# A change to a kernel

A Trainium2 kernel in Tile. Each change is traced through the code before it is run; then its result is given, and at the end why.

## The inputs

From the reference program:

~~~python
kernel_name = 'mk_decoder_preln_d2_seqx_r4_07c152'
~~~

The reference program's inputs, by name, type and shape:

~~~text
x: float32 [8, 512, 256]
ctx_1024: float32 [8, 512, 256]
mask_Bx1xSxS2_ik1: int32 [8, 1, 512, 512]
mask_BxS2_bk0: bool [8, 512]
L0_attn_Wq: float32 [256, 256]
L0_attn_Wk: float32 [256, 256]
L0_attn_Wv: float32 [256, 256]
L0_attn_gamma: float32 [1]
L0_xattn_adj: float32 [512, 512]
L0_xattn_Wq: float32 [256, 256]
L0_xattn_bq: float32 [256]
L0_xattn_Wk: float32 [256, 256]
L0_xattn_bk: float32 [256]
L0_xattn_Wv: float32 [256, 256]
L0_xattn_bv: float32 [256]
L0_xattn_Wo: float32 [256, 256]
L0_xattn_bo: float32 [256]
L0_ffn_wqkv: float32 [2, 256, 1536]
L0_ffn_q_scale: float32 [2, 64]
L0_ffn_k_scale: float32 [2, 64]
L0_ffn_wo: float32 [2, 512, 256]
L0_ffn_ln_g: float32 [2, 256]
L0_ffn_ln_b: float32 [2, 256]
L0_ffn_w1: float32 [2, 256, 1364]
L0_ffn_b1: float32 [2, 1364]
L0_ffn_w2: float32 [2, 682, 256]
L0_ffn_b2: float32 [2, 256]
L1_attn_wq: float32 [256, 256]
L1_attn_bq: float32 [256]
L1_attn_wk: float32 [256, 256]
L1_attn_bk: float32 [256]
L1_attn_wv: float32 [256, 256]
L1_attn_bv: float32 [256]
L1_attn_wo: float32 [256, 256]
L1_attn_bo: float32 [256]
L1_xattn_ln_gamma: float32 [256]
L1_xattn_ln_beta: float32 [256]
L1_xattn_Wq: float32 [256, 512]
L1_xattn_Wkv: float32 [256, 1024]
L1_xattn_Wout: float32 [512, 256]
L1_ffn_router_w: float32 [256, 8]
L1_ffn_w1: float32 [8, 256, 1024]
L1_ffn_w2: float32 [8, 1024, 256]
~~~

## The kernel

This version passes the check below. Parts that the changes do not touch are left out, as marked.

~~~python
import heapq
import itertools
from contextlib import ExitStack, contextmanager, nullcontext
import numpy as np
import concourse.bass as bass
import concourse.tile as tile
from concourse import bass_isa, mybir
from concourse.masks import make_identity
F32 = mybir.dt.float32
F32R = mybir.dt.float32r
BF16 = mybir.dt.bfloat16
I32 = mybir.dt.int32
# ... lines 13 to 19 left out
P = 128
B, S, C = 8, 512, 256
NST = S // P
NT = B * NST
# ... lines 24 to 31 left out
NEXP, CAP, FF = 8, 512, 1024
SUM_MIN, SUM_MAX = 1e-15, 1e15
WSLOT = 4352
class Decoder:
    def __init__(self, ctx, tc, t):
# ... lines 37 to 46 left out
        self.ident = self.alloc(self.const, [P, P], F32, "ident")
        make_identity(nc, self.ident)
# ... lines 49 to 55 left out
    def alloc(self, pool, shape, dtype, tag, bufs=None):
        self.n_names += 1
        return pool.tile(shape, dtype, tag=tag, name=f"{tag}_{self.n_names}", bufs=bufs)
# ... lines 59 to 73 left out
        rows, n = src.shape
# ... lines 75 to 78 left out
    def transpose4(self, srcs, tag="tr"):
        ps = self.bank(tag)
        for i, src in enumerate(srcs):
            self.nc.tensor.transpose(ps[:, i * P : (i + 1) * P], src, self.ident)
        return ps
    def rsqrt(self, pool, out, v, tag):
# ... lines 85 to 88 left out
        nc.vector.reciprocal(out, t)
# ... lines 90 to 118 left out
    def transposed_rows(self, pool, rows, tag, bufs=2):
# ... lines 120 to 174 left out
    def heads_out(self, pool, po, sums, n_heads, d, tag):
        nc = self.nc
        n = n_heads * d
        inv = self.alloc(pool, [P, n_heads], F32, tag + "_inv", bufs=2)
        nc.vector.reciprocal(inv, sums)
        o = self.alloc(pool, [P, n], F32, tag + "_o", bufs=2)
        nc.vector.tensor_tensor(
            o.rearrange("p (h d) -> p h d", d=d),
            po[:, :n].rearrange("p (h d) -> p h d", d=d),
            inv.unsqueeze(2).broadcast_to([P, n_heads, d]),
            ALU.mult,
        )
        ps = self.transpose4([o[:, i * P : (i + 1) * P] for i in range(n // P)], "pj")
        oT = self.alloc(pool, [P, n // P, P], F32, tag + "_oT", bufs=2)
        self.evac(oT.rearrange("p a b -> p (a b)"), ps[:, :n])
        return oT
# ... lines 191 to 194 left out
    def stage_self_attention(self, w):
        nc = self.nc
        wq, wk, wv = w
        with self.tc.tile_pool(name="sa", bufs=2) as pool:
            gamma = self.alloc(pool, [P, 1], F32, "gamma", bufs=1)
            nc.sync.dma_start(gamma, self.t["a_gamma"].broadcast_to([P, 1]))
# ... lines 201 to 227 left out
    def self_item(self, pool, b, i, fT, gT, h, xn, gamma):
# ... lines 229 to 239 left out
        def after():
            scale = self.alloc(pool, [P, 1], F32, "sa_scale", bufs=2)
            nc.vector.reciprocal(scale, total)
# ... lines 243 to 316 left out
    def cross_items(self, pool, b, i, qT, kT, v, bias, wo, bo):
# ... lines 318 to 336 left out
        def after():
            oT = self.heads_out(pool, po[0], sums, 16, 16, "xa")
            ps = self.bank("pj")
            nc.tensor.matmul(ps[:, :C], self.ones[:1, :], bo, start=True, stop=False)
            for k in range(2):
                nc.tensor.matmul(ps[:, :C], oT[:, k, :], wo[:, k, :], start=False, stop=(k == 1))
# ... lines 343 to 372 left out
    def local_attention(self, l, y, w):
        nc, t = self.nc, self.t
        wqkv, wo = w
        with self.tc.tile_pool(name="la", bufs=1) as pool:
# ... lines 377 to 389 left out
            for j, n in ((0, "c_qs"), (1, "c_ks")):
                nc.sync.dma_start(scale[:, j, :], t[n][l : l + 1, :].broadcast_to([P, 64]))
# ... lines 392 to 396 left out
            for b in range(B):
# ... lines 398 to 427 left out
                for i in range(NST):
                    q3 = qk[:, i, :].rearrange("p (h d) -> p h d", d=64)
                    nc.vector.tensor_tensor(
                        q3, q3, rn[:, i * 16 : (i + 1) * 16].unsqueeze(2).broadcast_to([P, 16, 64]), ALU.mult
# ... lines 432 to 437 left out
                    cos = tab["cos"][:, i].unsqueeze(2).broadcast_to([P, 2, 8, 64])
                    sin = tab["sin"][:, i].unsqueeze(2).broadcast_to([P, 2, 8, 64])
# ... lines 440 to 450 left out
    def local_items(self, pool, b, i, qkT, v, mask, y, wo):
# ... lines 452 to 472 left out
        def after():
            oT = self.heads_out(pool, po[0], sums, 8, 64, "la")
            ps = self.bank("pj")
            for k in range(4):
                nc.tensor.matmul(ps[:, :C], oT[:, k, :], wo[:, k, :], start=(k == 0), stop=(k == 3))
# ... lines 478 to 584 left out
    def scaled(self, pool, a, c, tag):
# ... lines 586 to 589 left out
        nc.vector.reciprocal(r, s)
        return s, r
    def stage_quantized_attention(self, w):
        nc, t = self.nc, self.t
        with self.tc.tile_pool(name="qa", bufs=1) as pool:
# ... lines 595 to 603 left out
            with self.tc.tile_pool(name="qa1", bufs=2) as tmp:
# ... lines 605 to 610 left out
                for j in range(4):
                    ps_s = self.bank("pj")
                    wi = self.alloc(tmp, [P, 2, C], F32, "qa_wi")
                    for o in range(2):
                        col = slice(2 * j + o, 2 * j + o + 1)
                        diag = self.alloc(tmp, [P, P], F32, "qa_diag")
                        nc.vector.tensor_scalar(diag, self.ident, ws[:, col], None, ALU.mult)
# ... lines 618 to 675 left out
            with self.tc.tile_pool(name="qa2", bufs=2) as tmp:
                for st in range(NST):
                    for tt in range(B):
                        prod = self.alloc(tmp, [P, B, C], F32, "qa_prod")
                        eng = nc.gpsimd if tt % 2 else nc.vector
                        eng.tensor_tensor(
                            prod, k_by_st[:, st],
                            q[:, tt * NST + st, :].unsqueeze(1).broadcast_to([P, B, C]), ALU.mult,
# ... lines 684 to 688 left out
            with self.tc.tile_pool(name="qa3", bufs=1) as tmp:
# ... lines 690 to 692 left out
                nc.vector.reciprocal(pr, ptop)
# ... lines 694 to 698 left out
            with self.tc.tile_pool(name="qa4", bufs=2) as tmp:
                for st in range(NST):
                    for tt in range(B):
                        prod = self.alloc(tmp, [P, B, 16, 16], F32, "qa_prod")
                        eng = nc.gpsimd if tt % 2 else nc.vector
                        eng.tensor_tensor(
                            prod, v_by_st[:, st].rearrange("p s (h d) -> p s h d", d=16),
                            aw[:, st, tt].rearrange("p h s -> p s h").unsqueeze(3).broadcast_to([P, B, 16, 16]),
# ... lines 707 to 711 left out
            with self.tc.tile_pool(name="qa5", bufs=2) as tmp:
# ... lines 713 to 718 left out
                nc.vector.reciprocal(mr, mtop)
# ... lines 720 to 740 left out
    def bias_rows(self, pool, wsc, xs, bias, n):
# ... lines 742 to 745 left out
        nc.vector.reciprocal(brow, bsc[:1, :])
# ... lines 747 to 750 left out
        ps = self.transpose4([xi[:, :P], xi[:, P:]])
# ... lines 752 to 754 left out
    def integer_softmax(self, pool, aw, qs):
# ... lines 756 to 763 left out
        inv = one("is_inv")
        nc.vector.reciprocal(inv, top)
        nc.vector.tensor_scalar(inv, inv, 127.0, None, ALU.mult)
# ... lines 767 to 770 left out
        for st in range(NST):
# ... lines 772 to 775 left out
            rows_bc = rows.unsqueeze(2).broadcast_to([P, n, B])
# ... lines 777 to 779 left out
            nc.vector.tensor_scalar(x, x, inv, MAGIC, ALU.mult, ALU.add)
# ... lines 781 to 803 left out
    def exponential_constants(self, one, top, qs):
# ... lines 805 to 809 left out
        nc.vector.reciprocal(rs, s)
        nc.vector.tensor_tensor(s2, s, s, ALU.mult)
        nc.vector.reciprocal(rs2, s2)
# ... lines 813 to 825 left out
        nc.vector.reciprocal(ix0, x0)
        nc.vector.tensor_scalar(half, ix0, -0.5, -0.5, ALU.mult, ALU.add)
        k16 = one("is_k16")
        nc.vector.reciprocal(k16, ci)
        nc.vector.tensor_scalar(k16, k16, 32767.0 / 2.0**30, None, ALU.mult)
        return dict(floor_x=floor_x, neg_x0=neg_x0, ix0=ix0, half=half, k16=k16, b=bi, c=ci)
    def share_factors(self, pool, rows):
# ... lines 833 to 836 left out
        nc.vector.reciprocal(rows, rows)
# ... lines 838 to 850 left out
    def stage_media_attention(self, w, out):
        nc, t = self.nc, self.t
        wq, wkv, wo = w
        with self.tc.tile_pool(name="ma", bufs=2) as pool:
# ... lines 855 to 861 left out
            for b in range(B):
# ... lines 863 to 867 left out
                nc.sync.dma_start(keys, t["e_mask"][b : b + 1, :].broadcast_to([P, S]))
# ... lines 869 to 905 left out
    def media_items(self, pool, b, i, qT, kT, v, bias, wo):
# ... lines 907 to 925 left out
        def after():
            oT = self.heads_out(pool, po[0], sums, 8, 64, "ma")
            ps = self.bank("pj")
            for k in range(4):
                nc.tensor.matmul(ps[:, :C], oT[:, k, :], wo[:, k, :], start=(k == 0), stop=(k == 3))
# ... lines 931 to 969 left out
    def route(self, pool, slot_in, slot_out, weight):
# ... lines 971 to 996 left out
        top_bc = top.unsqueeze(2).broadcast_to([P, NT, NEXP])
# ... lines 998 to 1001 left out
        nc.vector.reciprocal(gate, gate)
# ... lines 1003 to 1010 left out
        nc.vector.tensor_tensor(hot, e8, which.unsqueeze(2).broadcast_to([P, NT, NEXP]), ALU.is_equal)
# ... lines 1012 to 1061 left out
        rows = self.alloc(pool, [P, NST, C], F32, "ex_rows")
# ... lines 1063 to 1086 left out
class FastDecoder(Decoder):
# ... lines 1088 to 1094 left out
    def __init__(self, ctx, tc, t):
        super().__init__(ctx, tc, t)
        self.sums = self.alloc(self.dram, [self.N_SUMS, 4, S], F32, "sums")
        self.invs = self.alloc(self.dram, [self.N_SUMS, 4, S], F32, "invs")
        self.n_sums = 0
# ... lines 1100 to 1107 left out
    def stage_self_attention(self, w, ahead):
# ... lines 1109 to 1114 left out
        ) as psum:
            gamma = self.alloc(pool, [P, 1], F32, "gamma", bufs=1)
            nc.sync.dma_start(gamma, self.t["a_gamma"].broadcast_to([P, 1]))
            shift = self.alloc(pool, [P, 1], F32, "sa_shift", bufs=1)
            nc.vector.memset(shift, -self.SHIFT)
            inv = self.alloc(pool, [P, NT], F32, "sa_inv", bufs=1)
# ... lines 1121 to 1145 left out
            def turn(b):
                d = held[b]
                d["xnT"] = self.alloc(pool, [P, 2, S], F32, "sa_xnT")
                for c in range(2):
                    ps = bank("pj")
                    for i in range(NST):
                        nc.tensor.transpose(
                            ps[:, i * P : (i + 1) * P], d["xn"][:, i, c * P : (c + 1) * P], self.ident
# ... lines 1154 to 1186 left out
            def weigh(b):
                d = held[b]
                for j in range(NST):
# ... lines 1190 to 1197 left out
                    nc.vector.reciprocal(inv[:, at : at + 1], ps[:, C : C + 1])
                    nc.vector.tensor_tensor(scale, inv[:, at : at + 1], gamma, ALU.mult)
# ... lines 1200 to 1229 left out
            nc.vector.tensor_scalar(ok, inv, 1.0 / self.SHIFTED_MAX, 1.0 / self.SHIFTED_MIN, ALU.max, ALU.min)
            nc.vector.tensor_tensor(ok, ok, inv, ALU.is_equal)
# ... lines 1232 to 1235 left out
        for tag, shape, bufs in tiles:
# ... lines 1237 to 1288 left out
    def stage_cross_attention(self, ahead):
# ... lines 1290 to 1293 left out
        later = Background()
# ... lines 1295 to 1321 left out
        for e in range(2):
            nc.vector.tensor_tensor(
                qb[:, 2 * e : 2 * e + 2], bq, qsc[:, e : e + 1].broadcast_to([P, 2]), ALU.mult
# ... lines 1325 to 1327 left out
        ps = self.pj()
# ... lines 1329 to 1331 left out
        ps = self.pj()
# ... lines 1333 to 1339 left out
        def prepare(b):
            d = held[b] = {"v": v_pad[b % 2]}
            own = (first, second)[b % 2]
            def load():
# ... lines 1344 to 1349 left out
                nc.sync.dma_start(
                    self.slots[b * CAP : (b + 1) * CAP, :].rearrange("(p r) c -> p r c", p=P),
                    empty.unsqueeze(1).broadcast_to([P, CAP // P, self.WIDE]),
# ... lines 1353 to 1364 left out
            def behind():
                nc.gpsimd.tensor_tensor(x, x, bias.unsqueeze(1).broadcast_to([P, NST, C]), ALU.add)
# ... lines 1367 to 1371 left out
            def turn(c):
                ps = self.pj()
                for i in range(NST):
                    nc.tensor.transpose(
                        ps[:, i * P : (i + 1) * P], d["xn"][:, i, c * P : (c + 1) * P], self.ident
# ... lines 1377 to 1420 left out
            yield [Q[1]]
            yield [V[3], M[2]]
            yield []
            yield [M[3]]
        second = None
        for group in prepare(0):
            for thunk in group:
                thunk()
            yield
        yield Ahead.MAIN
        with self.tc.tile_pool(reuse_waits="tile", name="xa", bufs=2) as pool, self.tc.tile_pool(
            reuse_waits="tile", name="xps", bufs=1, space=PSUM
        ) as psum:
            second = pool
            self.pj = lambda: self.alloc(psum, [P, 512], F32, "pj")
            self.reserve(psum, ("pj", [P, 512], 1), ("po", [P, 512], 1), ("sc", [P, 2, 512], 3))
            v_pad.append(padded(1, pool))
            marks = []
            def paced(thunk):
                with self.tc.issue_after(marks[-2]):
                    thunk()
            def scores(n):
                b, rest = divmod(n, 16)
                G, kt = divmod(rest, 4)
                g, e = divmod(G, 2)
                d = held[b]
                d.setdefault("e", {})[rest] = pair = []
                for p in range(2):
                    pair.append(self.alloc(psum, [P, 2, 512], F32, "sc", bufs=3))
                for m in self.together(4):
                    r = (m + 2) % 4
                    rows = slice(32 * r, 32 * r + 32)
                    nc.tensor.matmul(
                        pair[r // 2][:, r % 2, :], d["k"][rows, g, kt * P : (kt + 1) * P], d["q"][rows, e, g, :],
                        start=True, stop=True,
                    )
            def soften(n):
                b, rest = divmod(n, 16)
                kt = rest % 4
                d = held[b]
                for p in range(2):
                    ex = self.alloc(pool, [P, 2, 512], F32, "x_e", bufs=6)
                    nc.scalar.activation(ex, d["e"][rest][p], AF.Exp)
                    nc.vector.tensor_tensor(
                        ex, ex, d["share"][:, kt, :].unsqueeze(1).broadcast_to([P, 2, 512]), ALU.mult
                    )
                    d["e"][rest][p] = ex
                marks.append(self.newest(mybir.EngineType.DVE))
            def weigh(n):
                b, rest = divmod(n, 16)
                G, kt = divmod(rest, 4)
                g, e = divmod(G, 2)
                d = held[b]
                if kt == 0:
                    d["po"] = self.alloc(psum, [P, 512], F32, "po")
                ex = d["e"].pop(rest)
                for m in self.together(4):
                    r = (m + 2) % 4
                    nc.tensor.matmul(
                        d["po"][32 * r : 32 * r + 32, :], d["v"][:, kt, 8 * g + 2 * r + e, :],
                        ex[r // 2][:, r % 2, :], start=(kt == 0), stop=(kt == 3),
                    )
                if kt == 3:
                    o = self.alloc(pool, [P, S], F32, "x_o", bufs=3)
                    nc.scalar.copy(o, d["po"])
                    if e == 0:
                        d["oT", g] = self.alloc(pool, [P, S], F32, "x_oT", bufs=5)
# ... lines 1488 to 1495 stand in the diff
                            for i in range(NST):
                                later.add(3 + i, lambda i=i: project_out(b, i))
                    def divide(rows):
                        for r in range(4):
                            nc.sync.dma_start(wide[at[r], :], rows[r : r + 1, :].broadcast_to([16, S]))
                        if e == 1:
                            later.add(2, multiply)
                    self.inverted(pool, o[0:P:32, :], later, divide)
            def project_out(b, i):
                ps = self.pj()
                for g in range(2):
                    nc.tensor.matmul(
                        ps[:, :C], held[b]["oT", g][:, i * P : (i + 1) * P], wo[:, g, :],
                        start=(g == 0), stop=(g == 1),
                    )
                x = self.x[:, b * NST + i, :]
                nc.vector.tensor_tensor(x, x, ps[:, :C], ALU.add)
                if i == 0:
                    rows = self.x[:, b * NST : (b + 1) * NST, :]
                    held[b]["norm"] = self.ln_pieces(pool, rows, lambda i: rows[:, i, :], "lt_ln")
                means, roots, normals = held[b]["norm"]
                means[i]()
                if i == NST - 1:
                    nc.sync.dma_start(self.away[b], self.x[:, b * NST : (b + 1) * NST, :])
                    for k, root in enumerate(roots):
                        later.add(1 + k, lambda root=root: paced(root))
                    for k, normal in enumerate(normals):
                        later.add(5 + k // 2, lambda normal=normal: paced(normal))
            turns = iter(range(10**6))
            def at_end():
                if next(turns) % 4 == 0:
                    return self.alloc(psum, [P, 512], F32, "pj")
                return self.alloc(psum, [P, 2, 512], F32, "sc", bufs=3)[:, 0, :]
            n = 16 * B
            ready = None
            for i in range(n + 2):
                if i < n:
                    if i % 16 == 0:
                        ready = prepare(i // 16 + 1) if i // 16 + 1 < B else iter(())
                    scores(i)
                    soften(i)
                if i >= 2:
                    weigh(i - 2)
                for thunk in next(ready, ()):
                    if len(marks) > 1:
                        paced(thunk)
                    else:
                        thunk()
                later.tick(2)
                if i == 1:
                    ahead.step()
                if i == n - 14:
                    early.close()
                if i >= n - 13:
                    paced(lambda: ahead.step(2))
                if i == n - 1:
                    self.pj = at_end
            ahead.step(100)
            later.drain()
    def residual(self, pool, b):
        x = self.alloc(pool, [P, NST, C], F32, "lf_x")
        self.nc.sync.dma_start(x, self.away[b])
        return x
    def local_attention(self, l, y, ahead):
        nc, t = self.nc, self.t
        wqkv, wo = self.load_local_attention(l)
        yield
        later = Background()
# ... lines 1564 to 1571 left out
        for j, n in ((0, "c_qs"), (1, "c_ks")):
            nc.sync.dma_start(scale[:, j, :], t[n][l : l + 1, :].broadcast_to([P, 64]))
# ... lines 1574 to 1579 left out
        def turn(b, k):
# ... lines 1581 to 1587 left out
            for i in range(NST):
                nc.tensor.transpose(
                    ps[:, i * P : (i + 1) * P], y[:, b * NST + i, k * P : (k + 1) * P], self.ident
# ... lines 1591 to 1627 left out
        def rotate(b, i, pieces=(0, 1, 2)):
# ... lines 1629 to 1632 left out
            cos = tab["cos"][:, i].unsqueeze(2).broadcast_to([P, 2, 8, 64])
            sin = tab["sin"][:, i].unsqueeze(2).broadcast_to([P, 2, 8, 64])
            if 0 in pieces:
                nc.vector.tensor_tensor(
                    q3, q3, rn.unsqueeze(2).broadcast_to([P, 16, 64]), ALU.mult
# ... lines 1638 to 1646 left out
        def turn_heads(b, i):
            d = held[b]
            for j in range(2):
                ps = self.pj()
                for c in range(4):
                    at = (4 * j + c) * P
                    nc.tensor.transpose(
                        ps[:, c * P : (c + 1) * P], d["rows", i][:, at : at + P], self.ident
# ... lines 1655 to 1682 left out
                [one((p, 2, 2), (r, 3)), one((t, 2))],
                [one((p, 3, 2)), one((t, 3))],
            ]
        second = None
        yield
        for thunks in prepare(0):
            for thunk in thunks:
                thunk()
                yield
        yield Ahead.MAIN
        with self.tc.tile_pool(
            reuse_waits="tile", name="la", bufs=2, side=sides[1]
        ) as pool, self.tc.tile_pool(reuse_waits="tile", name="lps", bufs=1, space=PSUM) as psum:
            second = pool
            self.pj = lambda: self.alloc(psum, [P, 512], F32, "pj", bufs=2)
            one, two = [P, 512], [P, 2, 512]
            if l:
                self.reserve(psum, ("sc", two, 2), ("pj", one, 2), ("po", one, 1), ("sum", one, 1))
            else:
                self.reserve(psum, ("sum", one, 1), ("po", one, 1), ("sc", two, 2), ("pj", one, 2))
            mask = self.alloc(pool, [P, NST, P], F32, "la_mask", bufs=1)
            nc.gpsimd.memset(mask, 1.0)
            for j in range(NST):
                sign = -1 if j % 2 else 1
                nc.gpsimd.affine_select(
                    out=mask[:, j, :], in_=mask[:, j, :], pattern=[[sign, P]], compare_op=ALU.is_ge,
                    fill=0.0, base=0, channel_multiplier=-sign,
                )
            mask = mask.rearrange("p j k -> p (j k)")
            def scores(n):
                b, c = divmod(n, 4)
                d = held[b]
                both = [self.alloc(psum, [P, 2, 512], F32, "sc", bufs=2) for half in range(2)]
                for m in self.together(8):
                    half, jj, r = m // 4, m // 2 % 2, m % 2
                    j = 2 * half + jj
                    to = min((j + 2) * P, S)
                    rows = slice(64 * r, 64 * r + 64)
                    nc.tensor.matmul(
                        both[half][:, r, jj * 256 : jj * 256 + to - j * P],
                        d["qkT"][rows, 4 + c, j * P : (j + 1) * P], d["qkT"][rows, c, j * P : to],
                        start=True, stop=True,
                    )
                for half, ps in enumerate(both):
                    n_cols = 384 if half else 512
                    ex = self.alloc(pool, [P, 2, 512], F32, "la_e", bufs=6)
                    nc.scalar.activation(ex[:, :, :n_cols], ps[:, :, :n_cols], AF.Exp, scale=-1.0)
                    nc.vector.tensor_tensor(
                        ex[:, :, :n_cols], ex[:, :, :n_cols],
                        mask[:, :n_cols].unsqueeze(1).broadcast_to([P, 2, n_cols]), ALU.mult,
                    )
                    d["e", 2 * c + half] = ex
            def over_keys(out, lhsT, ex, half, jj):
                j = 2 * half + jj
                to = min((j + 2) * P, S)
                nc.tensor.matmul(
                    out[:, j * P : to], lhsT(j), ex[:, jj * 256 : jj * 256 + to - j * P],
                    start=(j == 0), stop=(j == 3), skip_group_check=True,
                )
            def weigh(n):
                b, c = divmod(n, 4)
                d = held[b]
                d["po"] = self.alloc(psum, [P, 512], F32, "po")
                for m in self.together(8):
                    half, jj, r = m // 4, m // 2 % 2, m % 2
                    at = 128 * c + 64 * r
                    over_keys(
# ... lines 1750 to 1756 stand in the diff
                ps = self.alloc(psum, [P, 512], F32, "sum")
                for m in self.together(16):
                    hf, jj, r = m // 8, m // 4 % 2, m % 4
                    over_keys(
                        ps[32 * r : 32 * r + 32, :], lambda j: self.ones[:, :32],
                        d["e", 2 * (c - 1 + r // 2) + hf][:, r % 2, :], hf, jj,
                    )
                total = self.alloc(pool, [P, S], F32, "la_total")
                nc.scalar.copy(total, ps)
                def divide(rows):
                    for j in range(2):
                        oT = d["oT", c - 1 + j] = self.alloc(pool, [P, S], F32, "la_oT", bufs=6)
                        self.times_rows(pool, oT, d["o", c - 1 + j], rows[2 * j : 2 * j + 2, :], later)
                    if c == 3:
                        later.add(2, lambda: due.extend((b, i) for i in range(NST)))
                self.inverted(pool, total[0:P:32, :], later, divide)
            def project_out(b, i, ended=False):
                ps = self.pj() if ended else self.alloc(psum, [P, 512], F32, "sum")
                for c in range(4):
                    nc.tensor.matmul(
                        ps[:, :C], held[b]["oT", c][:, i * P : (i + 1) * P], wo[:, c, :],
                        start=(c == 0), stop=(c == 3),
                    )
                yt = y[:, b * NST + i, :]
                with self.tc.high_priority(self.AT_ONCE):
                    nc.vector.tensor_tensor(yt, yt, ps[:, :C], ALU.add)
            n = 8 * B
            ahead.step()
            due = []
            for pair in range(0, n + 2, 2):
                if pair < n:
                    if pair % 8 == 0:
                        ready = prepare(pair // 8 + 1) if pair // 8 + 1 < B else [()] * 8
                    scores(pair // 2)
                if pair >= 2:
                    weigh(pair // 2 - 1)
                for i in (pair, pair + 1):
                    with self.in_turn():
                        later.tick(1)
                    if i < n:
                        for thunk in ready[i % 8]:
                            with self.in_turn():
                                thunk()
                                later.tick(1)
                    if i == pair and due:
                        with self.in_turn():
                            project_out(*due.pop(0))
                    if i == n - 6:
                        early.close()
                    if i > n - 6:
                        with self.in_turn():
                            ahead.step()
            ahead.step(100)
            later.drain()
            for tile in due:
                project_out(*tile, ended=True)
    def local_ffn(self, l, y, ahead):
        nc, t = self.nc, self.t
        w1, w2 = self.load_local_ffn(l)
        last = l == 1
        yield
        with self.tc.tile_pool(
            name="lf", bufs=2, reuse_waits="tile", side="left" if last else "right"
        ) as pool:
            gb = self.alloc(pool, [P, 4], F32, "lf_gb", bufs=1)
            b1 = self.alloc(pool, [P, 2 * NHC - 1], F32, "lf_b1", bufs=1)
# ... lines 1823 to 1888 left out
            def turned(b):
                d = held[b]
                hnT = d["hnT"] = self.alloc(pool, [P, 2, S], F32, "lf_hnT")
                for c in range(2):
                    ps = self.pj()
                    for i in range(NST):
                        nc.tensor.transpose(
                            ps[:, i * P : (i + 1) * P], d["hn"][:, i, c * P : (c + 1) * P], self.ident
# ... lines 1897 to 1991 left out
    def integer_weights(self, pool, w):
# ... lines 1993 to 1999 left out
        ident = tile_("ident", [P, P], BF16)
        nc.vector.tensor_copy(ident, self.ident)
# ... lines 2002 to 2007 left out
        quads = self.ident.rearrange("p (q e d) -> p e q d", q=4, e=2)
        for e in range(2):
            nc.vector.tensor_reduce(even[:, e : e + 1], quads[:, e], AX.XY, ALU.add)
        at = tile_("at", [P, 4])
        spots = self.ident.rearrange("p (i k t) -> p k i t", i=NST, k=4)
# ... lines 2013 to 2024 left out
        with self.tc.tile_pool(reuse_waits="tile", name="qw0", bufs=2) as tmp:
            bias = self.alloc(tmp, [P, 4 * C], F32, "qw_bias", bufs=1)
            for j, n in enumerate(("d_bq", "d_bk", "d_bv", "d_bo")):
                nc.sync.dma_start(bias[:, j * C : (j + 1) * C], t[n].broadcast_to([P, C]))
            for j in range(4):
                ps_s = self.bank("pj")
                wi = self.alloc(tmp, [P, 2, C], F32, "qw_wi")
                for o in range(2):
                    col = slice(2 * j + o, 2 * j + o + 1)
                    diag = self.alloc(tmp, [P, P], F32, "qw_diag")
                    nc.vector.tensor_scalar(diag, self.ident, ws[:, col], None, ALU.mult)
# ... lines 2036 to 2040 left out
                nc.vector.reciprocal(rb[:, j * C : (j + 1) * C], ps_s[:, :C])
# ... lines 2042 to 2057 left out
    def bias_parts(self, out, rb, inv, tag):
        nc, part = self.nc, self.ident[:, :3]
        n = rb.shape[1]
        with self.tc.tile_pool(reuse_waits="tile", name=tag, bufs=1) as tmp:
# ... lines 2062 to 2064 left out
            nc.vector.tensor_scalar(v, rb, inv, MAGIC, ALU.mult, ALU.add)
# ... lines 2066 to 2076 left out
    def stage_quantized_attention(self, w):
        nc, q = self.nc, self.q
        wT, ident, ones, magic = q["wT"], q["ident"], q["ones"], q["magic"]
        tc = self.tc
        with tc.tile_pool(reuse_waits="tile", name="qa", bufs=1) as pool:
# ... lines 2082 to 2096 left out
            ) as psum:
# ... lines 2098 to 2115 left out
                def rows(i):
                    ps = [self.alloc(psum, [P, B, P], BF16, "tr", bufs=2) for c in range(2)]
                    for half in range(2):
# ... lines 2119 to 2130 left out
                        for c in range(2):
                            for j in range(4):
                                nc.tensor.transpose(
                                    ps[c][:, 4 * half + j], xi[:, j, c * P : (c + 1) * P], ident
# ... lines 2135 to 2192 left out
                def value_rows(i, half):
# ... lines 2194 to 2206 left out
                    nc.vector.tensor_tensor(
                        f, ps.rearrange("p a (b c) -> p (a b) c", c=C),
                        vrow.unsqueeze(1).broadcast_to([P, 4, C]), ALU.mult,
# ... lines 2210 to 2224 left out
            ) as psum:
                low = self.alloc(tmp, [P, 16, 4, B], BF16, "qa_low")
                nc.vector.tensor_scalar(
                    low, q["at"].unsqueeze(1).unsqueeze(3).broadcast_to([P, 16, 4, B]), -1.0, self.LOW,
                    ALU.add, ALU.mult,
                )
                for n in range(8):
                    ps = self.alloc(psum, [P, 4, 512], F32, "sc")
                    for r in range(4):
                        nc.tensor.matmul(
                            ps[:, r], ident, low.rearrange("p a b c -> p (a b c)"),
# ... lines 2236 to 2259 left out
            ) as psum:
# ... lines 2261 to 2273 left out
                nc.vector.reciprocal(pr, ptop)
# ... lines 2275 to 2285 left out
            ) as psum:
# ... lines 2287 to 2294 left out
                def turn(n):
                    a = aw[:, n]
                    nc.vector.tensor_scalar(a, a, pr, MAGIC, ALU.mult, ALU.add)
                    wide = self.alloc(tmp, [P, 16, 4, 4, B], BF16, "qa_wide")
                    for k in range(4):
                        nc.scalar.activation(
                            wide[:, :, :, k, :].rearrange("p a r s -> p r a s"), a, AF.Identity,
# ... lines 2302 to 2304 left out
                    for half in range(2):
                        ps = self.alloc(psum, [P, 8, P], BF16, "tr", bufs=4)
                        for i in range(8):
                            nc.tensor.transpose(
                                ps[:, i], wide[:, 8 * half + i].rearrange("p r k s -> p (r k s)"), ident
# ... lines 2310 to 2344 left out
            nc.vector.reciprocal(mr, mtop)
# ... lines 2346 to 2349 left out
            nc.vector.reciprocal(osc_inv, osc)
# ... lines 2351 to 2354 left out
            ) as psum:
                orow = self.alloc(tmp, [P, C], F32, "qa_orow_s", bufs=1)
                for n in range(0, 8, 2):
                    ps = [self.alloc(psum, [P, 8, P], BF16, "tr", bufs=4) for c in range(2)]
                    for h in range(2):
# ... lines 2360 to 2363 left out
                        for c in range(2):
                            for m in range(4):
                                nc.tensor.transpose(
                                    ps[c][:, 4 * h + m], mi[:, m, c * P : (c + 1) * P], ident
# ... lines 2368 to 2377 left out
                for b in range(B):
# ... lines 2379 to 2388 left out
                    with self.tc.issue_after(ahead) if b else nullcontext():
                        nc.vector.tensor_tensor(o, ps, orow.unsqueeze(1).broadcast_to([P, NST, C]), ALU.mult)
# ... lines 2391 to 2407 left out
        ps = self.alloc(psum, [P, 1, S], F32, tag, bufs=bufs)
        at = slice(g * P, (g + 1) * P)
# ... lines 2410 to 2416 left out
    def keys_values(self, pool, psum, rows, room, tag, bufs, outs=None):
# ... lines 2418 to 2453 left out
    def integer_softmax(self, pool, aw, qs, tops):
# ... lines 2455 to 2460 left out
        inv = one("is_inv")
        nc.vector.reciprocal(inv, top)
        nc.vector.tensor_scalar(inv, inv, 127.0, None, ALU.mult)
# ... lines 2464 to 2466 left out
        for i in range(4):
# ... lines 2468 to 2470 left out
            rows_bc = rows.unsqueeze(2).broadcast_to([P, n, B])
# ... lines 2472 to 2475 left out
            nc.scalar.activation(x, x, AF.Identity, bias=magic[:, 0:1], scale=inv)
# ... lines 2477 to 2498 left out
    def stage_media_attention(self, w, out):
        nc, t = self.nc, self.t
        wq, wkv, wo = w
        later = Background()
        with self.tc.tile_pool(reuse_waits="tile", name="ma", bufs=2) as pool, self.tc.tile_pool(
            reuse_waits="tile", name="mps", bufs=1, space=PSUM
        ) as psum:
# ... lines 2506 to 2512 left out
            route = self.routing(pool, psum, later, out)
            def prepare(b):
# ... lines 2515 to 2526 left out
                def turn(c):
                    ps = self.alloc(psum, [P, 512], F32, "pj", bufs=2)
                    for i in range(NST):
                        nc.tensor.transpose(
                            ps[:, i * P : (i + 1) * P], d["xn"][:, i, c * P : (c + 1) * P], self.ident
# ... lines 2532 to 2568 left out
            def weigh(n):
# ... lines 2570 to 2586 left out
                if b == B - 1:
                    spread_sums(d, c)
                    if c == 3:
                        for i in range(NST):
                            project_out(b, i)
# ... lines 2592 to 2602 left out
                def divide(rows):
                    for j in range(2):
                        oT = d["oT", c - 1 + j] = self.alloc(pool, [P, S], F32, "ma_oT", bufs=6)
                        self.times_rows(pool, oT, d["o", c - 1 + j], rows[2 * j : 2 * j + 2, :], later)
                    if c == 3:
                        for i in range(NST):
                            later.add(4, lambda i=i: project_out(b, i))
                self.inverted(pool, total[0:P:32, :], later, divide)
            def spread_sums(d, c):
# ... lines 2612 to 2617 left out
                inv = self.alloc(pool, [P, S], F32, "ma_total")
                nc.vector.reciprocal(inv, ps)
                oT = d["oT", c] = self.alloc(pool, [P, S], F32, "ma_oT", bufs=6)
                nc.vector.tensor_tensor(oT, d["o", c], inv, ALU.mult)
                nc.sync.dma_start(
                    self.invs[self.n_sums, 2 * (c % 2) : 2 * (c % 2) + 2, :], inv[0:P:64, :]
                )
                self.n_sums += c % 2
            def project_out(b, i):
                ps = self.alloc(psum, [P, 512], F32, "pj", bufs=2)
                for c in range(4):
                    nc.tensor.matmul(
                        ps[:, :C], held[b]["oT", c][:, i * P : (i + 1) * P], wo[:, c, :],
                        start=(c == 0), stop=(c == 3),
                    )
                x = self.x[:, b * NST + i, :]
                nc.vector.tensor_tensor(x, x, ps[:, :C], ALU.add)
                if i == NST - 1:
                    route(b)
# ... lines 2637 to 2640 left out
            for pair in range(0, n + 2, 2):
# ... lines 2642 to 2649 left out
                for i in (pair, pair + 1):
# ... lines 2651 to 2655 left out
                    with self.in_turn():
                        later.tick(2)
            later.drain()
# ... lines 2659 to 2676 left out
    def routing(self, pool, psum, later, out):
# ... lines 2678 to 2691 left out
        def route(b):
# ... lines 2693 to 2713 left out
            def turn(c):
                ps = self.alloc(psum, [P, 512], F32, "pj", bufs=2)
                for i in range(NST):
                    nc.tensor.transpose(
                        ps[:, i * P : (i + 1) * P], d["rows"][:, i, c * P : (c + 1) * P], self.ident
# ... lines 2719 to 2730 left out
            def choose():
# ... lines 2732 to 2735 left out
                wide = top.unsqueeze(2).broadcast_to([P, NST, NEXP])
                nc.vector.tensor_tensor(hot, d["logits"], wide, ALU.is_equal)
                nc.vector.tensor_tensor(ex, ex, wide, ALU.subtract)
# ... lines 2739 to 2741 left out
                nc.vector.tensor_tensor(
                    hot, e8, which.unsqueeze(2).broadcast_to([P, NST, NEXP]), ALU.is_equal
                )
                nc.vector.tensor_reduce(top, ex, AX.X, ALU.add)
                nc.vector.reciprocal(gate, top)
# ... lines 2747 to 2777 left out
                nc.vector.tensor_scalar(d["to"], slot, self.NOWHERE, None, ALU.add)
# ... lines 2779 to 2790 left out
            later.add(1, stats)
            later.add(2, norm)
            later.add(3 + slow, lambda: turn(0))
            later.add(4 + slow, lambda: turn(1))
            later.add(5 + slow, logits)
            later.add(6 + slow, choose)
            later.add(8 + 2 * slow, count)
            later.add(9 + 2 * slow, place)
            for i in range(NST):
                later.add(10 + 2 * slow + i, lambda i=i: send(i))
# ... lines 2801 to 2805 left out
    def stage_moe(self, w, out):
# ... lines 2807 to 2809 left out
        ) as psum:
# ... lines 2811 to 2813 left out
                parts = [(slice(0, NST), slice(0, self.WIDE))]
                if e == 0:
                    parts = [(slice(i, i + 2), slice(0, C)) for i in range(0, NST, 2)]
                    parts.append((slice(0, NST), slice(C, self.WIDE)))
                for i, c in parts:
                    ins = nc.sync.dma_start(rows[:, i, c], slots[:, i, c]).ins
                    for other in self.sent:
                        self.wait_for(ins, other)
                return rows
            def turn(rows):
                rowsT = self.alloc(pool, [P, 2, CAP], F32, "ex_rowsT")
                for c in range(2):
                    ps = self.alloc(psum, [P, 512], F32, "tr")
                    for i in range(NST):
                        nc.tensor.transpose(
                            ps[:, i * P : (i + 1) * P], rows[:, i, c * P : (c + 1) * P], self.ident
                        )
                    nc.vector.tensor_copy(rowsT[:, c, :], ps)
                to = self.alloc(pool, [P, NST], U32, "ex_to")
                nc.vector.tensor_copy(to, rows[:, :, self.WIDE - 1])
                return rowsT, to
            rows = take(0)
            rowsT, to = turn(rows)
            for e in range(NEXP):
                w1, w2 = w
                if e + 1 < NEXP:
                    rows_next = take(e + 1)
                    w = self.load_expert(e + 1)
                hT = self.alloc(pool, [P, FF // P, CAP], F32, "ex_hT")
                for f in range(FF // P):
                    ps = self.alloc(psum, [P, 512], F32, "up")
                    for k in range(2):
                        nc.tensor.matmul(
                            ps, w1[:, k, f * P : (f + 1) * P], rowsT[:, k, :], start=(k == 0), stop=(k == 1)
                        )
                    nc.scalar.activation(hT[:, f, :], ps, AF.Gelu_apprx_tanh)
                if e + 1 < NEXP:
                    rowsT, to_next = turn(rows_next)
                for i in range(NST):
                    ps = self.alloc(psum, [P, 512], F32, "po")
                    for f in range(FF // P):
                        nc.tensor.matmul(
                            ps[:, :C], hT[:, f, i * P : (i + 1) * P], w2[:, f, :],
                            start=(f == 0), stop=(f == FF // P - 1),
                        )
                    o = self.alloc(pool, [P, C], F32, "ex_o", bufs=6)
                    nc.vector.scalar_tensor_tensor(
                        o, ps[:, :C], rows[:, i, 2 * C : 2 * C + 1], rows[:, i, C : 2 * C], ALU.mult, ALU.add
                    )
                    nc.gpsimd.indirect_dma_start(
                        out, bass.IndirectOffsetOnAxis(ap=to[:, i : i + 1], axis=0), o, None,
                        bounds_check=B * S - 1, oob_is_err=False,
                    )
                if e + 1 < NEXP:
                    rows, to = rows_next, to_next
                if e == 1:
                    self.guard(pool, psum)
    def inverted(self, pool, rows, later, then):
        nc = self.nc
        at = self.n_sums
        self.n_sums += 1
        small = self.alloc(pool, [P, 16], F32, "x_sums", bufs=3)
        inv = self.alloc(pool, [P, 16], F32, "x_inv", bufs=3)
        nc.sync.dma_start(self.sums[at], rows)
        nc.sync.dma_start(small, self.sums[at].rearrange("r (a c) -> (r a) c", c=16))
        def invert():
            nc.vector.reciprocal(inv, small)
# ... lines 2881 to 2886 stand in the diff
        n = rows.shape[0]
        for r in range(n):
            part = slice(r * P // n, (r + 1) * P // n)
            nc.sync.dma_start(wide[part, :], rows[r : r + 1, :].broadcast_to([P // n, S]))
        later.add(2, lambda: nc.gpsimd.tensor_tensor(out, o, wide, ALU.mult))
    def guard(self, pool, psum):
        nc = self.nc
        assert self.n_sums == self.N_SUMS
        n = self.N_SUMS * 4 * S // P
        self.bad = self.alloc(self.const, [1, 1], I32, "g_bad")
        r = self.alloc(pool, [P, n], F32, "g_r", bufs=1)
        c = self.alloc(pool, [P, n], F32, "g_c", bufs=1)
        least = self.alloc(pool, [P, 1], F32, "g_least", bufs=1)
        nc.sync.dma_start(
            r.rearrange("p (n c) -> p n c", c=16), self.invs.rearrange("n r (a c) -> (r a) n c", c=16)
        )
        nc.vector.tensor_scalar(c, r, 1.0 / SUM_MAX, 1.0 / SUM_MIN, ALU.max, ALU.min)
        nc.vector.tensor_tensor(c, c, r, ALU.is_equal)
        nc.vector.tensor_reduce(least, c, AX.X, ALU.min)
        nc.vector.tensor_tensor(least, least, self.ok, ALU.min)
        ps = self.alloc(psum, [P, 512], F32, "tr")
        nc.tensor.matmul(ps[:1, :1], least, self.ones[:, :1], start=True, stop=True)
        nc.vector.tensor_scalar(self.bad, ps[:1, :1], float(P), None, ALU.is_lt)
    def out_of_bounds(self):
        return self.nc.values_load(self.bad[0:1, 0:1], min_val=0, max_val=1)
class Ahead:
    MAIN = "main"
    def __init__(self, gen):
        self.gen, self.at_main, self.result = gen, gen is None, None
    def step(self, n=1):
        while n and not self.at_main:
            self.at_main = next(self.gen) is self.MAIN
            n -= 1
    def run(self):
        self.step(10**6)
        assert next(self.gen, None) is None
class Background:
    def __init__(self):
        self.now, self.n, self.heap = 0, 0, []
    def add(self, delay, thunk):
        heapq.heappush(self.heap, (self.now + delay, self.n, thunk))
        self.n += 1
    def tick(self, most):
        while most and self.heap and self.heap[0][0] <= self.now:
            heapq.heappop(self.heap)[2]()
            most -= 1
        self.now += 1
    def drain(self):
        while self.heap:
            self.tick(1)
def stages(d, out):
    w = d.load_self_attention()
    d.clear_slots()
    w_next = d.load_cross_attention()
    with d.banks():
        d.stage_self_attention(w)
    w, w_next = w_next, d.load_local_attention(0)
    with d.banks():
        d.stage_cross_attention(w)
    with d.banks():
        w = d.stage_local_transformer(w_next, d.load_quantized_attention)
    w_next = d.load_media_attention()
    with d.banks():
        d.stage_quantized_attention(w)
    w, w_next = w_next, d.load_expert(0)
    with d.banks():
        d.stage_media_attention(w, out)
# ... lines 2954 to 3094 left out
~~~

## The check

Each version is built for the chip and then run in the instruction-level simulator with its race detector on. The run must end, and the outputs must be finite and agree with the reference within bounds. A version can fail by a data race, a semaphore race, a deadlock, NaN or inf, wrong values, a read of memory that it has not written, or a refusal by the build. The simulator fills memory that was never written with NaN and refuses most reads of bytes that still belong to an earlier tile. Tile gives a tile its slot at its first write; tiles of one tag take their slots in the order in which the code first writes them, while other ready work may be reordered; a deadlock over slots is found when the kernel is built. The race detector takes semaphore waits and drains, with what follows from them, as order. Queue order serves between TensorE's matmuls and transposes, except in the row-tile case below; on another engine it does not order a compute instruction's write after an earlier compute instruction's read, whatever the distance. It also counts as data races, when nothing orders them, two engines on one PSUM bank and 32-partition quadrant, reads included; two matmuls from different row tiles of one tiling mode into one bank and quadrant; and two Pool instructions in which different Q7 cores both read or both write the same 16 partitions, the cores being counted from each operand's start partition. A wait on an engine's compute instruction covers its earlier compute instructions. Most reads of SBUF or PSUM bytes last written under another tensor's name are refused, padding included.

## Change 1, to the kernel above

~~~diff
--- before.py
+++ after.py
@@ -1488,8 +1488,18 @@
                         d["wide", g] = self.alloc(pool, [P, S], F32, "x_wide")
                     oT, wide = d["oT", g], d["wide", g]
                     at = [slice(32 * r + 16 * e, 32 * r + 16 * e + 16) for r in range(4)]
-                    for r in range(4):
-                        nc.sync.dma_start(oT[at[r], :], o[32 * r + 1 : 32 * r + 17, :])
+                    def join():
+                        for r in range(4):
+                            nc.sync.dma_start(oT[at[r], :], o[32 * r + 1 : 32 * r + 17, :])
+                    if (b, g) == (B - 1, 1):
+                        if e == 0:
+                            self.last_divided(pool, o, wide, later, join)
+                        else:
+                            self.last_spread(pool, o, join)
+                            for i in range(NST):
+                                later.add(1 + i, lambda i=i: project_out(b, i))
+                        return
+                    join()
                     def multiply():
                         nc.gpsimd.tensor_tensor(oT, oT, wide, ALU.mult)
                         if g == 1:
@@ -1750,7 +1760,7 @@
                         d["po"][64 * r : 64 * r + 64, :], lambda j: d["v"][:, j, at : at + 64],
                         d["e", 2 * c + half][:, r, :], half, jj,
                     )
-                o = d["o", c] = self.alloc(pool, [P, S], F32, "la_o", bufs=3)
+                o = d["o", c] = self.alloc(pool, [P, S], F32, "la_o", bufs=4)
                 nc.scalar.copy(o, d["po"])
                 if c % 2 == 0:
                     return
@@ -2881,6 +2891,32 @@
             nc.sync.dma_start(self.invs[at].rearrange("r (a c) -> (r a) c", c=16), inv)
         later.add(3, invert)
         later.add(5, lambda: then(self.invs[at]))
+    def last_divided(self, pool, o, wide, later, join):
+        self.heads = self.alloc(pool, [P, P], F32, "x_heads", bufs=1)
+        self.nc.gpsimd.tensor_copy(
+            self.heads.rearrange("p (r m) -> p r m", m=32),
+            self.ident[:, 0:P:32].unsqueeze(2).broadcast_to([P, 4, 32]),
+        )
+        def divide(rows):
+            for r in range(4):
+                self.nc.sync.dma_start(
+                    wide[32 * r : 32 * r + 32, :], rows[r : r + 1, :].broadcast_to([32, S])
+                )
+            later.add(2, multiply)
+        def multiply():
+            self.nc.gpsimd.tensor_tensor(o, o, wide, ALU.mult)
+            join()
+        self.inverted(pool, o[0:P:32, :], later, divide)
+    def last_spread(self, pool, o, join):
+        nc = self.nc
+        ps = self.pj()
+        nc.tensor.matmul(ps, self.heads, o, start=True, stop=True)
+        inv = self.alloc(pool, [P, S], F32, "x_wide")
+        nc.vector.reciprocal(inv, ps)
+        nc.vector.tensor_tensor(o, o, inv, ALU.mult)
+        join()
+        nc.sync.dma_start(self.invs[self.n_sums], inv[0:P:32, :])
+        self.n_sums += 1
     def times_rows(self, pool, out, o, rows, later):
         nc = self.nc
         wide = self.alloc(pool, [P, S], F32, "x_wide", bufs=2)
~~~

### Trace

1. Hunks in order.
 - Hunk 1, cross attention `weigh`: the four DMAs `oT[at[r], :] <- o[32 * r + 1 : 32 * r + 17, :]` move into `join()`. For `(b, g) == (7, 1)` the e=0 turn calls `last_divided`. The e=1 turn calls `last_spread` and queues `later.add(1 + i, ... project_out(b, i))`, then returns. Tags: x_o, x_oT, x_wide.
 - Hunk 2: `la_o` goes from 3 to 4 buffers of [P, 512] F32.
 - Hunk 3: two new methods. They touch x_heads (new, [P, P]), x_wide, one PSUM tile from `self.pj()`, and `self.invs`, `self.sums`, `self.n_sums`.

2. Ordinary trips, for example b=0, g=0, e=0. The condition is false, so `join()` runs at the place where the four DMAs stood, and the rest is unchanged. `join` closes over the `o`, `oT` and `at` of this `weigh` call, so no late rebinding occurs. A middle trip, b=7, g=0, behaves the same. Only G=2 and G=3 of b=7 differ.

3. Hunk 2. One more [P, 512] F32 buffer adds 2048 bytes per partition in the pool "la". The total cannot be formed because the other tiles of that pool are partly left out. The growth is small, and the extra slot changes no order that a reader relies on.

4. `x_heads` values. The copy writes `heads[p, 32r+m] = ident[p, 32r]`, which is 1 only at p = 32r. The matmul computes `heads.T @ o`, so `ps[32r+m, s] = o[32r, s]`. Row 32r is the sum row, since `inverted` takes `o[0:P:32, :]` for the sums. Every row of a 32-row head block therefore gets its own sum. The copy covers all 512 bytes per partition of `heads` at i=125, ahead of the matmul in code. GpSimd reads SBUF and writes SBUF, which is legal. The matmul output is 512 fp32 columns, one bank, and VectorE's reciprocal takes that PSUM tile as its only tensor input. These operands are in order.

5. Bookkeeping of `n_sums`. `inverted` raises it once for e=0. `last_spread` writes `self.invs[self.n_sums]` from `inv[0:P:32, :]`, shape [4, 512], and raises it once for e=1. That makes two for the pair, as in the old path, so the assert in `guard` keeps its count, and the row of `invs` is written.

6. Slots of x_wide. The pool is built with bufs=2, and the `x_wide` requests give no count in `last_spread`. First writes in code order are: wide of b=7 g=0 (its divide), `inv` at i=129, then wide of g=1 (its divide, step 8). The g=0 pair of b=7 ends at n=119, i=121; its divide is due five later and its multiply two after that, at i=128. With the normal pace, each entry run when due, the old wide would be finished with before `inv` needs a slot; a backlog of one trip would reverse that, but the tag has two slots. No cycle is visible here.

7. When do the e=0 rows of the last `oT` get written? Under the old code they were written at once, in the e=0 turn. Now `join` for e=0 is called only from the `multiply` of `last_divided`, which `divide` queues by `later.add(2, multiply)`. And `divide` itself is queued by `later.add(5, ...)` in `inverted`. So the question is whether that precedes `project_out(7, i)`, which reads all 128 rows of `held[b]["oT", g][:, i * P : (i + 1) * P]`.

8. Running the queue by hand. `tick` is called once per loop trip, after `weigh`, and adds 1 to `now`. Let T be `now` at the e=0 turn.
 - e=0 ends at n = 7*16+11 = 123, so `weigh(123)` runs at i=125: invert due T+3, divide due T+5.
 - e=1 ends at n = 127, so `weigh(127)` runs at i=129, the last trip of `range(130)`, with `now` = T+4. `last_spread` runs; its `join()` writes rows 32r+16..32r+31 of `oT`. Then project_out 0, 1, 2, 3 are queued, due T+5, T+6, T+7, T+8.
 - The tick of i=129 has `now` = T+4, so it cannot take divide, whose due is T+5. After it `now` = T+5 and the loop ends.
 - `later.drain()` calls `tick(1)`. At T+5 the head is divide (due T+5, earlier number than project_out 0). It runs and queues multiply due T+7, with a number larger than all four projections.
 - Next of these: project_out 0 (due T+5).
 - Next: project_out 1 (due T+6).
 - Next: project_out 2 and multiply are both due T+7; the tie falls to the smaller number, project_out 2.
 - Next: multiply, with the e=0 `join()`.
 - Next: project_out 3.

9. Could a backlog in the heap reverse this? Entries pop by due time and number. An older entry left over would make divide pop at a later `now`, and so push multiply's due further out; the projections' dues stay fixed. More delay only lets more projections go ahead of `join`. Even divide at its earliest gives multiply T+7 behind project_out 0 at T+5. An offset in `now` from left-out lines cancels, because all dues are relative to T. Nothing in the printed lines reverses the order.

10. What does project_out 0 then read? Its g=1 matmul reads all 128 partitions of columns 0..127 of the last `oT`. Rows 32r..32r+15 have not been written under this tile: the only write so far in program order is the e=1 `join`. Tile derives dependencies from the order of the traced accesses, so it makes the later e=0 `join` wait for this read instead of the reverse. There are two x_oT tiles per b, 16 in all, over `bufs=5`. The slot of the last one therefore carries bytes of an earlier x_oT tile in the missing rows. The simulator refuses such a read; had the bytes been fresh they would be NaN.

11. Remaining places. In `last_divided`, `o` is multiplied in place by GpSimd after the sums DMA, a write after read that Tile orders. Each `wide` block of 32 rows is filled by DMA before that multiply. The x_o count of 3 covers G=1, 2, 3 of b=7, with G=0's tile having had its readers issued by i=124 at the normal pace. Neither adds an earlier failure.

12. Weighing. The queue order of step 8 is fixed while the code is traced and holds for every schedule: three of the four last projections are issued before the e=0 half of `oT` exists. The build has no evident reason to refuse, since a partly written tile has a slot. The forecast is a simulator refusal at the first of those matmuls, for reading bytes that still belong to an earlier tile. Wrong values or NaN would be the next candidates if the read were let through.

Verdict before the run: it reads memory that it has not written, or goes out of bounds (chance of passing: 4 in 100).

### Result

The version read memory that it had not written, or went out of bounds.

~~~text
RuntimeError: Attempt to read data for sbuf tensor x_oT_1320_5018 (id: 785) accessed memory that's potentially conflicting with
  - x_oT_1018_3834 (line 58, 
~~~

## Trying a fix

Steps 8 to 10 found it: the refused `x_oT_1320_5018` is likely the last `oT`, and `x_oT_1018_3834` an earlier tile in its slot; the message is cut there. A repair must queue the projections behind the e=0 `join()`, whatever the backlog, so they are queued there.

~~~diff
--- before.py
+++ after.py
@@ -1494,9 +1494,11 @@
                     if (b, g) == (B - 1, 1):
                         if e == 0:
-                            self.last_divided(pool, o, wide, later, join)
+                            def finish():
+                                join()
+                                for i in range(NST):
+                                    later.add(1 + i, lambda i=i: project_out(b, i))
+                            self.last_divided(pool, o, wide, later, finish)
                         else:
                             self.last_spread(pool, o, join)
-                            for i in range(NST):
-                                later.add(1 + i, lambda i=i: project_out(b, i))
                         return
                     join()
~~~

The e=0 multiply is due no earlier than T+7, after `last_spread` at T+4, so both halves of `oT` are written in program order before any projection is queued. `drain` runs until the heap is empty, so the late entries still run. No tile or byte is added. The remaining risk is a second fault hidden behind the refusal, in the inverse arithmetic, in `guard`, or in local attention with its fourth `la_o` buffer. Chance of passing: 87 in 100.

The patched version passed the check.

The run confirms that queueing the projections from `finish()` removes the refusal and that the whole version passes; the patched version was not run on a chip. It cures the fault: both halves of `oT` are written before any projection is traced. It gives up the early queueing of the last four projections, whose `later` entries now start after `multiply`. No run tested the `la_o` hunk alone, so it is not proven by itself.

## Why change 1 failed

The deciding rule comes from the check: most reads of bytes that still belong to an earlier tile are refused, this matmul's among them. Before the change, the e=0 turn issued its four DMAs at once, and the projections were queued only by the e=1 `multiply`, so both halves preceded every read. On a chip the early matmuls would multiply an older tile's rows, so the code settles that those outputs would be wrong (not run).

The trace in hindsight. Step 8 decided it, with step 7 posing the question: `multiply` shares its due with projection 2 and loses the tie by number. Step 8 leaves out the last `root` thunk, due T+5, and the `normal` thunks that `project_out(6, 3)` queues five or more ticks ahead. They can push its later entries back, but they do not put `multiply` ahead of projection 2. The message settles the doubt in step 10 between fresh bytes and an earlier tile. The count of three in steps 8 and 12 assumes no backlog in the heap; with one, as step 9 allows, all four could go first. Step 3 leaned on left-out lines and step 6 on the normal pace; the patched version keeps both parts as they were and passed, so the extra buffer fits and the slots of `x_wide` do not deadlock.

To carry over. When a change moves a tile's write into a queued callback, or into a chain of them, add up the whole chain of delays and compare it with the due time of every reader that is queued separately, ties by number and the final drain included. Queueing the readers from the callback that makes the last write settles their order without the sum.
